# A change to a kernel

A Trainium2 kernel in raw Bass. Each change is traced through the code before it is run; then its result is given, and at the end why.

## The inputs

From the reference program:

~~~python
kernel_name = 'mk_decoder_postln_d1_seqx_r8_1d619e'
~~~

The reference program's inputs, by name, type and shape:

~~~text
x: float32 [4, 256, 128]
ctx_1024: float32 [4, 256, 128]
L0_attn_w_qkv: float32 [128, 384]
L0_attn_b_qkv: float32 [384]
L0_attn_w_out: float32 [128, 128]
L0_attn_b_out: float32 [128]
L0_xattn_Wq: float32 [128, 128]
L0_xattn_bq: float32 [128]
L0_xattn_Wk: float32 [128, 128]
L0_xattn_bk: float32 [128]
L0_xattn_Wv: float32 [128, 128]
L0_xattn_bv: float32 [128]
L0_xattn_Wo: float32 [128, 128]
L0_xattn_bo: float32 [128]
L0_ffn_router_w: float32 [16, 128]
L0_ffn_gate_up_w: float32 [16, 128, 256]
L0_ffn_down_w: float32 [16, 128, 128]
L0_ffn_shared_gate_w: float32 [256, 128]
L0_ffn_shared_up_w: float32 [256, 128]
L0_ffn_shared_down_w: float32 [128, 256]
~~~

## The kernel

This version passes the check below. Parts that the changes do not touch are left out, as marked.

~~~python
from contextlib import ExitStack
import numpy as np
import concourse.bass as bass
from concourse import mybir
F32 = mybir.dt.float32
F32R = mybir.dt.float32r
BF16 = mybir.dt.bfloat16
U32 = mybir.dt.uint32
ALU = mybir.AluOpType
ACT = mybir.ActivationFunctionType
AX = mybir.AxisListType
B, S, D, H, HD = 4, 256, 128, 16, 8
WINDOW = 128
HALF = WINDOW // 2
N_TOK = B * S
P = 128
NT = S // P
E, TOP_K, F = 16, 2, 128
NSH = 2
NE = E + NSH
EPS = 1e-5
SCALE = float(HD) ** -0.5
BAND = P + HALF
MASKED = -1e30
NJ = 2 * B
NPART = 3
ZERO0, NM0 = 64, 96
KS_ROWS, KT_ROWS = 96, 99
AHEAD = 23
VW = 32
CH = 512
NC = N_TOK // CH
PT_RING, W_RING = 8, 8
W_AHEAD = 4
DOWN_LAG = 3
H_RING = DOWN_LAG + 1
GU_CH = 2 * 2 * F
MOE0 = NJ * H
EARLY0, EARLY_STEP, EARLY = 111, 2, 9
LAST = MOE0 + NC * NE - EARLY + 8
BQ, BK, BV, XQ, XQS, XK, XKS, XV = range(8)
WQ, WQS, WK, WKS, WV, WO = range(6)
def is_local(j):
    return j < B
def tasks_at(n):
    out = []
    for j in range(NJ):
        at = {"q": -40, "q_hi": -39, "q_mid": -38, "v": -29, "stack": -31} if is_local(j) else \
             {"v": -29, "q": -34, "q_hi": -33, "q_mid": -31, "stack": -30}
        at.update({"neg_max": H - AHEAD, "nm_turn": H - AHEAD + 3, "o_even": 10, "o_odd": 18,
                   "norm0": 20, "norm1": 22, "o_turn": 24, "proj": 26, "ln": 27, "y_turn": 29})
        if not is_local(j):
            at.update({"k": -48, "k_hi": -46, "k_mid": -44, "route": 31, "gates": 33, "w_turn": 36})
        if j == NJ - 1:
            at.update({"o_odd": 16, "norm0": 17, "norm1": 18, "o_turn": 19, "proj": 20, "ln": 20, "y_turn": 21,
                       "route": 22, "gates": 22, "w_turn": 23})
        out += [(name, j) for name, d in at.items() if n == H * j + d]
    return out
STEPS = range(-48, LAST)
A_TASKS = [t for n in STEPS for t in tasks_at(n) if t[0] in ("q", "k", "v", "nm_turn")]
K_ORDER = [j for n in STEPS for name, j in tasks_at(n) if name == ("q" if is_local(j) else "k")]
E_TASKS = [t for n in STEPS for t in tasks_at(n) if t[0] in ("norm0", "norm1", "o_turn", "proj", "y_turn", "route",
                                                             "w_turn")]
def unit_step(m):
    return EARLY0 + EARLY_STEP * m if m < EARLY else MOE0 + m - EARLY
def unit_at(n):
    found = [m for m in range(EARLY) if unit_step(m) == n] if n < MOE0 else [n - MOE0 + EARLY]
    return found[0] if found else None
def weigh_step(g):
    return 4 * g + 6 if g < 4 * NJ - 1 else MOE0
ROUTED_LAST = H * (NJ - 1) + 22
def expert_order(i):
    return (E + i) if i < NSH else i - NSH
def decoder_layer(nc, t, scratch_parts, scratch_w, out):
    ctx = ExitStack()
    with ctx:
        def sb(name, shape, dt=F32):
            return ctx.enter_context(nc.sbuf_tensor(name, shape, dt))
        def sem(name):
            return ctx.enter_context(nc.semaphore(name))
        def bank(name):
            return ctx.enter_context(nc.psum_tensor(name, [P, 512], F32))
# ... lines 83 to 102 left out
        parts = [sb("q_parts", [P, NPART, S], BF16), sb("k_parts", [P, NPART, S], BF16)]
        q_stack = [sb(f"q_stack{i}", [P, H, S], BF16) for i in range(3)]
        k_stack = [sb(f"k_stack{i}", [P, H, S], BF16) for i in range(3)]
        v_ones = [sb(f"v_ones{i}", [P, NT, H, VW]) for i in range(3)]
        row_max = [sb(f"row_max{i}", [P, NT, H]) for i in range(2)]
        nm_rest = sb("nm_rest", [P, 2, NT, H])
        nm = sb("nm", [P, NT, NPART, H], BF16)
        nm_t = sb("nm_t", [NPART * H, S], BF16)
        probs = sb("probs", [P, PT_RING, NT * S])
        oT = sb("oT", [P, 4, S])
        denom = sb("denom", [P, H])
# ... lines 114 to 117 left out
        var_eps, rstd = sb("var_eps", [P, NT]), sb("rstd", [P, NT])
        y1, y1_res = sb("y1", [P, B * NT, D]), sb("y1_res", [P, B * NT, D])
        y1T = sb("y1T", [P, N_TOK])
        y2 = sb("y2", [P, B * NT, D])
        y2T = sb("y2T", [P, N_TOK])
        y2T_hi, y2T_lo = sb("y2T_hi", [P, N_TOK], F32R), sb("y2T_lo", [P, N_TOK], F32R)
        logits = sb("logits", [P, NT, E])
        top, top_at = sb("top", [P, NT, 8]), sb("top_at", [P, NT, 8], U32)
        top_f = sb("top_f", [P, NT, 8])
        gate_e, gate_s = sb("gate_e", [P, NT, TOP_K]), sb("gate_s", [P, NT, TOP_K])
        pick = sb("pick", [P, NT, E])
        w_full = sb("w_full", [P, NT, E])
        wT = sb("wT", [E, S])
        w_bc = [stack[:, :, :].rearrange("p h s -> p (h s)").bitcast(F32).rearrange("p (a n) -> p a n", n=CH)[:, i]
                for stack in (q_stack[0], k_stack[0]) for i in range(W_RING // 2)]
        spare = q_stack[2][:, :, :].rearrange("p h s -> p (h s)").bitcast(F32).rearrange("p (a b c) -> p a b c",
                                                                                          a=2, b=2)
        silu, h_raw = spare[:, 0], spare[:, 1]
        h_w = sb("h_w", [P, H_RING, CH])
        spare = k_stack[2][:, 0:8, :].rearrange("p h s -> p (h s)").bitcast(F32).rearrange("p (a n d) -> p a n d",
                                                                                          a=2, d=D)
        z3, y3 = spare[:, 0], spare[:, 1]
        stats3, mean_var3 = sb("stats3", [P, 4, 6]), sb("mean_var3", [P, 4, 2])
        var_eps3, rstd3 = sb("var_eps3", [P, 4]), sb("rstd3", [P, 4])
        half_neg3 = sb("half_neg3", [P, 4])
        ps_s = [bank("ps_s0"), bank("ps_s1")]
        ps_t = [bank("ps_t0"), bank("ps_t1")]
        ps_o = [bank("ps_o0"), bank("ps_o1")]
        ps_a, ps_e = bank("ps_a"), bank("ps_e")
        ld_first, ld_v, ld_cross, ld_tok = sem("ld_first"), sem("ld_v"), sem("ld_cross"), sem("ld_tok")
        masks_ready = sem("masks_ready")
        ld_gu, ld_down = [sem("ld_gu0"), sem("ld_gu1")], sem("ld_down")
        rows_zero = [sem(f"rows_zero{i}") for i in range(3)]
        ones_fixed, cols_fixed = sem("ones_fixed"), sem("cols_fixed")
        res_ready = sem("res_ready")
        a_filled, e_filled = sem("a_filled"), sem("e_filled")
        roped = [sem("q_roped"), sem("k_roped")]
        full_ready = [sem("q_full_ready"), sem("k_full_ready")]
        hi_ready = [sem("q_hi"), sem("k_hi")]
        rest_ready = [sem("q_rest_ready"), sem("k_rest_ready")]
# ... lines 158 to 165 left out
        t_scored, exp_done = sem("t_scored"), sem("exp_done")
        pv_done, o_out = sem("pv_done"), sem("o_out")
        o_norm, o_turned, z_ready = sem("o_norm"), sem("o_turned"), sem("z_ready")
        var_ready, rstd_ready, y_ready = sem("var_ready"), sem("rstd_ready"), sem("y_ready")
        yT_ready, y2_split = sem("yT_ready"), sem("y2_split")
        y1_res_ready = sem("y1_res_ready")
        logits_ready = sem("logits_ready")
        top_ready, gate_exp, w_ready, wT_ready = sem("top_ready"), sem("gate_exp"), sem("w_ready"), sem("wT_ready")
        w_scr = sem("w_scr")
        w_bc_ready = [sem(f"w_bc_ready{i}") for i in range(W_RING)]
        gu_split = sem("gu_split")
        gu_done, silu_done, gu_read = sem("gu_done"), sem("silu_done"), sem("gu_read")
        h_ready, down_done = sem("h_ready"), sem("down_done")
        var3_ready, rstd3_ready, y3_ready = sem("var3_ready"), sem("rstd3_ready"), sem("y3_ready")
        stored = sem("stored")
        dve_step = sem("dve_step")
        pool_step = sem("pool_step")
        def tok(b):
            return slice(b * S, (b + 1) * S)
        def a_turn(name, j):
            return A_TASKS.index((name, j))
        def e_turn(name, j):
            return E_TASKS.index((name, j))
        def turn_of(side, j):
            return K_ORDER.index(j) if side else j
        def q_cols(j, kt):
            return (HALF * kt, BAND) if is_local(j) else (0, S)
        def routed(m):
            return (m // NE) * E + max(0, m % NE - NSH)
        def gu_banks(m):
            return ps_s if m < EARLY or (m - EARLY) % 2 else ps_t
        def banks_before(m):
            return m - 1 if m < EARLY else (None, EARLY - 1)[m - EARLY] if m < EARLY + 2 else m - 2
        def down_bank(c):
            return ps_o[1] if c else ps_a
        def zero_rows(stack):
            return stack[ZERO0:96, :, :].bitcast(U32)
        block = ctx.enter_context(nc.Block())
        @block.sync
        def _(sp):
            sp.dma_start(w_attn[:, 0:2], t["w_attn"][:, 0:2]).then_inc(ld_first, 16)
            sp.dma_start(xT[:, tok(0)], t["xT"][:, tok(0)]).then_inc(ld_first, 16)
            sp.dma_start(bias[:], t["bias"]).then_inc(ld_first, 16)
            sp.dma_start(w_attn[:, 2:4], t["w_attn"][:, 2:4]).then_inc(ld_v, 16)
            sp.dma_start(xT[:, S:N_TOK], t["xT"][:, S:N_TOK]).then_inc(ld_tok, 16)
            sp.dma_start(x_tok[:], t["x"].rearrange("(n p) d -> p n d", p=P)).then_inc(ld_tok, 16)
            sp.dma_start(out_bias[:], t["out_bias"].partition_broadcast(P)).then_inc(ld_tok, 16)
            def write_parts(side, j):
                sp.wait_ge(lo_ready[side], turn_of(side, j) + 1)
                sp.wait_ge(mid_ready[side], turn_of(side, j) + 1)
                sp.dma_start(scratch_parts[j, side].rearrange("a p t -> p a t"),
                             parts[side][:, :, :]).then_inc(scr_written[side], 16)
            def read_stack(side, j):
# ... lines 219 to 223 left out
                src = scratch_parts[j, side].rearrange("a (d h) t -> a d (h t)", d=HD)
                dst = (q_stack, k_stack)[side][j % 3][0:NPART * NPART * HD].rearrange("p h t -> p (h t)")
                if side == 0:
                    sp.dma_start(dst, src.rearrange("a d n -> (a d) n").partition_broadcast(NPART)
                                 ).then_inc(stacked[side][j % 3], 16)
                else:
# ... lines 230 to 233 left out
            for n in STEPS:
                for name, j in tasks_at(n):
# ... lines 236 to 244 left out
                    if name == "stack" and j == 1:
# ... lines 246 to 249 left out
                        sp.dma_start(w_down[:], t["w_down"]).then_inc(ld_down, 16)
                        sp.dma_start(w_router[:], t["w_router"]).then_inc(ld_down, 16)
                        sp.dma_start(iota[:], t["iota"]).then_inc(ld_down, 16)
                if n % 8 == 2 and 0 <= n // 8 < NE // 2:
                    k = n // 8
                    if k >= 2:
                        sp.wait_ge(gu_split, 2 * (k - 1))
                    sp.dma_start(w_gu[:, k % 2, :], t["w_gu"][:, k * GU_CH:(k + 1) * GU_CH]).then_inc(ld_gu[k % 2], 16)
                unit = unit_at(n)
                if unit is not None:
                    for m in (range(W_AHEAD) if unit == 0 else [unit + W_AHEAD - 1]):
                        if m >= NC * NE or m % NE < NSH:
                            continue
                        r = routed(m)
                        c = m // NE
                        sp.wait_ge(w_scr, 16 * 2 * (c + 1))
                        if r == 0:
                            sp.wait_ge(t_scored, H * (NJ - 1))
                        if r >= W_RING:
                            prev = r - W_RING
                            sp.wait_ge(h_ready, prev + 1)
                        sp.dma_start(w_bc[r % W_RING],
                                     scratch_w[expert_order(m % NE), c * CH:(c + 1) * CH].partition_broadcast(P)
                                     ).then_inc(w_bc_ready[r % W_RING], 16)
                    for c in range(NC):
                        if unit == NE * (c + 1) + DOWN_LAG + 4:
                            sp.wait_ge(y3_ready, c + 1)
                            sp.dma_start(out[c * CH:(c + 1) * CH, :].rearrange("(n p) d -> p n d", p=P),
                                         y3[:]).then_inc(stored, 16)
            sp.wait_ge(stored, 16 * NC)
        @block.tensor
        def _(pe):
            def first_scores(j, i):
                unit = H * j + i
                qt, pair = i // 8, i % 8
                k0, width = q_cols(j, qt)
                dst = ps_s[unit % 2]
                if i == 0:
                    pe.wait_ge(stacked[0][j % 3], 16 * (j // 3 + 1))
                    pe.wait_ge(stacked[1][j % 3], 16 * NPART * (j // 3 + 1))
                if unit >= 2:
                    pe.wait_ge(max_ready, unit - 1)
                if is_local(j):
                    if unit == 0:
                        pe.wait_ge(masks_ready, 3)
                    pe.matmul(dst[:, 0:2 * width],
                              ident_b[:, :],
                              band[:, qt * BAND:(qt + 1) * BAND].unsqueeze(1).to_broadcast([P, 2, BAND]),
                              start=True, stop=False, skip_group_check=True)
                for k in range(2):
                    h = 2 * pair + k
                    last = pe.matmul(dst[:, k * width:(k + 1) * width],
                                     q_stack[j % 3][0:KS_ROWS, h, qt * P:(qt + 1) * P],
                                     k_stack[j % 3][0:KS_ROWS, h, k0:k0 + width],
                                     start=not is_local(j), stop=True, skip_group_check=True)
                last.then_inc(s_scored, 1)
            def second_scores(j, h):
# ... lines 307 to 312 left out
                if unit >= 2:
                    pe.wait_ge(exp_done, unit - 1)
                width = q_cols(j, 0)[1]
                if is_local(j):
# ... lines 317 to 325 left out
            def weigh_values(j, g):
# ... lines 327 to 329 left out
                if g % 2 == 0 and j >= 1:
                    pe.wait_ge(o_out, 2 * (j - 1) + g // 2 + 1)
                for kt in range(NT):
                    q0, width = q_cols(j, kt)
# ... lines 334 to 355 left out
            def turn_e(name, j):
                k = e_turn(name, j)
                if k:
# ... lines 359 to 367 left out
                    elif last == "y_turn":
                        pe.wait_ge(y2_split, i - B + 1)
                    elif last == "route":
                        pe.wait_ge(logits_ready, i - B + 1)
                    else:
                        pe.wait_ge(wT_ready, i - B + 1)
            def task(name, j):
# ... lines 375 to 408 left out
                elif name in ("norm0", "norm1"):
                    turn_e(name, j)
                    qt = int(name[-1])
                    pe.wait_ge(o_out, 2 * j + 2)
                    for g in range(4):
                        last = pe.transpose(ps_e[:, g * P:(g + 1) * P], oT[:, g, qt * P:(qt + 1) * P], ident[:, :])
# ... lines 415 to 427 left out
                elif name == "y_turn":
                    turn_e(name, j)
                    pe.wait_ge(y_ready, j + 1)
                    y = y1 if is_local(j) else y2
                    for qt in range(NT):
                        last = pe.transpose(ps_e[:, qt * P:(qt + 1) * P], y[:, b * NT + qt, :], ident[:, :])
                    last.then_inc(e_filled, 1)
                elif name == "route":
# ... lines 436 to 439 left out
                    for qt in range(NT):
                        at = b * S + qt * P
                        last = pe.matmul(ps_e[:, qt * E:(qt + 1) * E], y2T[:, at:at + P], w_router[:, :],
                                         start=True, stop=True)
                    last.then_inc(e_filled, 1)
                elif name == "w_turn":
                    turn_e(name, j)
                    pe.wait_ge(w_ready, b + 1)
                    for qt in range(NT):
                        last = pe.transpose(ps_e[0:E, qt * P:(qt + 1) * P], w_full[:, qt, :], ident[:, :])
                    last.then_inc(e_filled, 1)
            def gate_up(m):
                c, e = m // NE, expert_order(m % NE)
                if m == 0:
                    pe.wait_ge(gu_split, 2 * NE // 2)
                    pe.wait_ge(max_ready, NJ * H)
                if m == EARLY:
                    pe.wait_ge(exp_done, NJ * H)
                if m % NE == 0:
                    pe.wait_ge(y2_split, 2 * (c + 1))
                if banks_before(m) is not None:
                    pe.wait_ge(gu_read, banks_before(m) + 1)
                for k, dst in enumerate(gu_banks(m)):
                    col = (2 * e + k) * F
                    for i, (w, y) in enumerate(((w_gu_hi, y2T_hi), (w_gu_hi, y2T_lo), (w_gu_lo, y2T_hi))):
                        last = pe.matmul(dst[:, :], w[:, col:col + F], y[:, c * CH:(c + 1) * CH],
                                         start=(i == 0), stop=(i == 2))
                last.then_inc(gu_done, 1)
            def down(m):
                c, e = m // NE, expert_order(m % NE)
                if e < E:
                    pe.wait_ge(h_ready, routed(m) + 1)
                else:
                    pe.wait_ge(gu_read, m + 1)
                if m == 0:
                    pe.wait_ge(ld_down, 48)
                if m == 0:
                    pe.wait_ge(nm_turned, NJ)
                if m == NE:
                    pe.wait_ge(o_out, 2 * NJ)
                for k in range(CH // P):
                    last = pe.matmul(down_bank(c)[:, k * D:(k + 1) * D], h_w[:, m % H_RING, k * P:(k + 1) * P],
                                     w_down[:, e, :],
                                     start=(m % NE == 0 and k == 0), stop=(m % NE == NE - 1),
                                     skip_group_check=True)
                last.then_inc(down_done, 1)
            def keep_warm(products):
                pe.wait_ge(masks_ready, 3)
                for _ in range(products):
                    pe.matmul(ps_t[0][:, 0:NT * BAND], ident_b[:, :], band[:, :], start=True, stop=True,
                              skip_group_check=True)
            for n in STEPS:
                if n == -AHEAD:
                    keep_warm(24)
                if 0 <= n < MOE0:
                    second_scores(n // H, n % H)
                if 0 <= n + AHEAD < MOE0:
                    first_scores((n + AHEAD) // H, (n + AHEAD) % H)
                m = unit_at(n)
                if m is not None and m < NC * NE and n >= MOE0:
                    gate_up(m)
                for g in range(4 * NJ):
                    if weigh_step(g) == n:
                        weigh_values(g // 4, g % 4)
                for name, j in tasks_at(n):
                    task(name, j)
                if m is not None and n < MOE0:
                    gate_up(m)
                if m is not None and DOWN_LAG <= m < NC * NE + DOWN_LAG:
                    down(m - DOWN_LAG)
        @block.vector
        def _(dve):
            chain = [0]
            def link(ins):
                chain[0] += 1
                ins.then_inc(dve_step, 1)
                dve.wait_ge(dve_step, chain[0])
            dve.memset(zero_rows(q_stack[0]), 0)
            dve.memset(zero_rows(k_stack[0]), 0).then_inc(rows_zero[0], 1)
            for i in range(3):
                dve.memset(k_stack[i][NM0:KT_ROWS, :, :].bitcast(U32), 0x3F803F80).then_inc(ones_fixed, 1)
            def maxima(j, i):
                unit = H * j + i
                qt, pair = i // 8, i % 8
                width = q_cols(j, 0)[1]
                dve.wait_ge(s_scored, unit + 1)
                if i == 0 and j >= 2:
                    dve.wait_ge(nm_ready, j - 1)
                dve.tensor_reduce(row_max[j % 2][:, qt, 2 * pair:2 * pair + 2],
                                  ps_s[unit % 2][:, 0:2 * width].rearrange("p (k w) -> p k w", k=2),
                                  AX.X, ALU.max).then_inc(max_ready, 1)
            def rope_side(side, j):
# ... lines 532 to 542 left out
                dve.scalar_tensor_tensor(rope[side][:, 1, :], ps_a[:, S:2 * S], bias[:, b0 + 1:b0 + 2], sin_t[:, :],
                                         ALU.add, ALU.mult).then_inc(roped[side], 1)
            def layer_norm_stats(src, st, mv, ve, tiles, ready):
                for k in range(tiles):
                    last = dve.bn_stats(st[:, k, :], src[:, k, :])
                link(last)
                for k in range(tiles):
                    last = dve.bn_aggr(mv[:, k, :], st[:, k, :])
                link(last)
                dve.tensor_scalar(ve[:, :], mv[:, :, 1], EPS, None, ALU.add).then_inc(ready, 1)
            def task(name, j):
                b = j % B
# ... lines 555 to 569 left out
                if name in ("norm0", "norm1"):
# ... lines 571 to 574 left out
                    ins = dve.tensor_tensor(o_tok[:, qt, :].rearrange("p (h c) -> p h c", c=HD), o[:, :, 0:HD],
                                            denom[:, :].unsqueeze(2).to_broadcast([P, H, HD]), ALU.mult)
                    ins.then_inc(o_norm, 1)
                if name == "proj":
                    dve.wait_ge(e_filled, e_turn(name, j) + 1)
# ... lines 580 to 585 left out
                    ins = dve.tensor_tensor(z[:, :, :].rearrange("p n d -> p (n d)"), ps_e[:, 0:NT * D],
                                            res[:, b * NT:(b + 1) * NT, :].rearrange("p n d -> p (n d)"), ALU.add)
                    ins.then_inc(z_ready, 1)
                    dve.wait_ge(z_ready, j + 1)
                    layer_norm_stats(z, stats, mean_var, var_eps, NT, var_ready)
# ... lines 591 to 598 left out
                if name == "y_turn" and not is_local(j):
                    dve.wait_ge(yT_ready, j + 1)
                    dve.tensor_tensor(y2T_lo[:, tok(b)], ps_e[:, 0:S], y2T_hi[:, tok(b)].bitcast(F32),
                                      ALU.subtract).then_inc(y2_split, 1)
                if name == "route":
                    dve.wait_ge(e_filled, e_turn(name, j) + 1)
                    ins = dve.tensor_copy(logits[:, :, :].rearrange("p n e -> p (n e)"), ps_e[:, 0:NT * E])
                    ins.then_inc(logits_ready, 1)
                    dve.wait_ge(logits_ready, b + 1)
                    for k in range(NT):
# ... lines 609 to 611 left out
                    for k in range(NT):
                        last = dve.max_index(top_at[:, k, :], top[:, k, :], logits[:, k, :])
                    link(last)
                    link(dve.tensor_copy(top_f[:, :, :], top_at[:, :, :]))
                if name == "gates":
                    dve.wait_ge(gate_exp, b + 1)
                    link(dve.tensor_scalar(gate_s[:, :, :], gate_e[:, :, :], 1.0, None, ALU.add))
                    link(dve.reciprocal(gate_s[:, :, :], gate_s[:, :, :]))
                    for k in range(NT):
                        last = dve.tensor_scalar(pick[:, k, :], iota[:, :], top_f[:, k, 0:1], gate_s[:, k, 0:1],
                                                 ALU.is_equal, ALU.mult)
                    link(last)
                    if b >= 1:
                        dve.wait_ge(e_filled, e_turn("w_turn", j - 1) + 1)
                    for k in range(NT):
                        last = dve.tensor_scalar(w_full[:, k, :], iota[:, :], top_f[:, k, 1:2], gate_s[:, k, 1:2],
                                                 ALU.is_equal, ALU.mult)
                    link(last)
                    dve.tensor_tensor(w_full[:, :, :], w_full[:, :, :], pick[:, :, :], ALU.add).then_inc(w_ready, 1)
            def hidden(m):
                e = expert_order(m % NE)
                gate_bank, up_bank = gu_banks(m)
                dve.wait_ge(silu_done, m + 1)
                if e >= E and m >= H_RING:
                    dve.wait_ge(down_done, m - H_RING + 1)
                if m >= 2 and routed(m - 1):
                    dve.wait_ge(h_ready, routed(m - 1))
                dst = h_raw[:, m % 2, :] if e < E else h_w[:, m % H_RING, :]
                if unit_step(m) > ROUTED_LAST:
                    ins = dve.tensor_tensor(dst, silu[:, m % 2, :], up_bank[:, :], ALU.mult)
                else:
                    link(dve.scalar_tensor_tensor(silu[:, m % 2, :], silu[:, m % 2, :], 1.0, gate_bank[:, :],
                                                  ALU.add, ALU.mult))
                    ins = dve.scalar_tensor_tensor(dst, silu[:, m % 2, :], 0.5, up_bank[:, :], ALU.mult, ALU.mult)
                ins.then_inc(gu_read, 1)
            def gated(m):
                if expert_order(m % NE) < E:
                    r = routed(m)
                    dve.wait_ge(gu_read, m + 1)
                    dve.wait_ge(w_bc_ready[r % W_RING], 16 * (r // W_RING + 1))
                    if m >= H_RING:
                        dve.wait_ge(down_done, m - H_RING + 1)
                    dve.tensor_tensor(h_w[:, m % H_RING, :], h_raw[:, m % 2, :], w_bc[r % W_RING],
                                      ALU.mult).then_inc(h_ready, 1)
            def last_norm_stats(c):
                dve.wait_ge(down_done, NE * (c + 1))
                if c:
                    dve.wait_ge(y3_ready, c)
                link(dve.tensor_tensor(z3[:, :, :].rearrange("p n d -> p (n d)"), down_bank(c)[:, :],
                                       y2[:, 4 * c:4 * c + 4, :].rearrange("p n d -> p (n d)"), ALU.add))
                layer_norm_stats(z3, stats3, mean_var3, var_eps3, 4, var3_ready)
            def last_norm(c):
                dve.wait_ge(rstd3_ready, c + 1)
                if c:
                    dve.wait_ge(stored, 16 * c)
                for k in range(4):
                    last = dve.tensor_scalar(y3[:, k, :], z3[:, k, :], mean_var3[:, k, 0:1], rstd3[:, k:k + 1],
                                             ALU.subtract, ALU.mult)
                last.then_inc(y3_ready, 1)
            for n in STEPS:
                if 0 <= n + AHEAD < MOE0:
                    maxima((n + AHEAD) // H, (n + AHEAD) % H)
                for name, j in tasks_at(n):
                    task(name, j)
                m = unit_at(n)
                if m is not None and m < NC * NE:
                    hidden(m)
                if m is not None and 1 <= m <= NC * NE:
                    gated(m - 1)
                for c in range(NC):
                    if m == NE * (c + 1) + DOWN_LAG:
                        last_norm_stats(c)
                    if m == NE * (c + 1) + DOWN_LAG + 1:
                        last_norm(c)
        @block.scalar
        def _(act):
            def exponentials(j, h):
                unit = H * j + h
                width = NT * q_cols(j, 0)[1]
                act.wait_ge(t_scored, unit + 1)
                if unit >= PT_RING:
                    act.wait_ge(pv_done, (unit - PT_RING) // 4 + 1)
                act.activation(probs[:, unit % PT_RING, 0:width], ps_t[unit % 2][:, 0:width], ACT.Exp,
                               scale=SCALE).then_inc(exp_done, 1)
            def hi_part(side, j):
                k = turn_of(side, j)
                act.wait_ge(full_ready[side], k + 1)
                if k:
                    act.wait_ge(scr_written[side], 16 * k)
                act.activation(parts[side][:, 0, :], full[side][:, :], ACT.Copy).then_inc(hi_ready[side], 1)
            def mid_part(side, j):
                act.wait_ge(rest_ready[side], turn_of(side, j) + 1)
                act.activation(parts[side][:, 1, :], rest[side][:, :], ACT.Copy).then_inc(mid_ready[side], 1)
            def task(name, j):
                b = j % B
                if name == "q" and is_local(j):
                    act.wait_ge(a_filled, a_turn(name, j) + 1)
                    for side in (0, 1):
                        if j:
                            act.wait_ge(rest_ready[side], turn_of(side, j))
                        ins = act.activation(full[side][:, :], ps_a[:, side * S:(side + 1) * S], ACT.Identity,
                                             bias=bias[:, BQ + side:BQ + side + 1])
                        ins.then_inc(full_ready[side], 1)
                if name == "q_hi":
                    for side in ((0, 1) if is_local(j) else (0,)):
# ... lines 717 to 733 left out
                if name == "nm_turn":
# ... lines 735 to 740 left out
                    if j >= 3:
                        act.wait_ge(t_scored, H * (j - 2))
                    act.dma_start(q_stack[j % 3][NM0:KT_ROWS, :, :], nm_t[:, :]).then_inc(nm_stacked[j % 2], 16)
                if name in ("o_even", "o_odd"):
                    k = int(name == "o_odd")
                    act.wait_ge(pv_done, 4 * j + 2 * k + 2)
                    if j and k == 0:
                        act.wait_ge(e_filled, e_turn("norm1", j - 1) + 1)
                    act.activation(oT[:, 2 * k:2 * k + 2, :].rearrange("p g s -> p (g s)"), ps_o[k][:, :],
                                   ACT.Copy).then_inc(o_out, 1)
                if name == "o_turn":
                    act.wait_ge(e_filled, e_turn(name, j) + 1)
                    col = BV if is_local(j) else XV
                    act.activation(oT_n[:, :], ps_e[:, 0:S], ACT.Identity,
                                   bias=bias[:, col:col + 1]).then_inc(o_turned, 1)
                if name == "y_turn":
                    act.wait_ge(e_filled, e_turn(name, j) + 1)
# ... lines 758 to 762 left out
                if name == "route":
                    act.wait_ge(top_ready, b + 1)
                    act.activation(gate_e[:, :, :], top[:, :, 0:TOP_K], ACT.Exp, scale=-1.0).then_inc(gate_exp, 1)
                if name == "w_turn":
                    act.wait_ge(e_filled, e_turn(name, j) + 1)
                    if b:
                        act.wait_ge(w_scr, 16 * b)
                    act.activation(wT[:, :], ps_e[0:E, 0:S], ACT.Copy).then_inc(wT_ready, 1)
                    act.wait_ge(wT_ready, b + 1)
                    act.dma_start(scratch_w[:, tok(b)], wT[:]).then_inc(w_scr, 16)
            def gate(m):
                act.wait_ge(gu_done, m + 1)
                if m == 0:
                    act.wait_ge(t_scored, H * (NJ - 2))
                if m >= 2:
                    act.wait_ge(gu_read, m - 1)
                gate_bank = gu_banks(m)[0]
                if unit_step(m) > ROUTED_LAST:
                    act.activation(silu[:, m % 2, :], gate_bank[:, :], ACT.Silu).then_inc(silu_done, 1)
                else:
                    act.activation(silu[:, m % 2, :], gate_bank[:, :], ACT.Tanh, scale=0.5).then_inc(silu_done, 1)
            for n in STEPS:
                if n == -16:
                    act.memzero(zero_rows(q_stack[2]))
                    act.memzero(zero_rows(k_stack[2])).then_inc(rows_zero[2], 1)
                if 0 <= n < MOE0:
                    exponentials(n // H, n % H)
                for name, j in tasks_at(n):
                    task(name, j)
                m = unit_at(n)
                if m is not None and m < NC * NE:
                    gate(m)
        @block.gpsimd
        def _(pool):
            for m in (ident_b, ident):
                pool.memset(m[:], 0.0).then_inc(pool_step, 1)
# ... lines 799 to 813 left out
            pool.memset(half_neg[:], -0.5)
            pool.memset(half_neg3[:], -0.5).then_inc(pool_step, 1)
            pool.wait_ge(pool_step, 6)
            pool.memset(zero_rows(q_stack[1]), 0).then_inc(pool_step, 1)
            pool.memset(zero_rows(k_stack[1]), 0).then_inc(rows_zero[1], 1)
            pool.wait_ge(pool_step, 7)
            pool.wait_ge(rows_zero[1], 1)
            def fix_columns(i):
                pool.memset(v_ones[i][:, :, :, HD + 1:VW], 0.0)
                pool.memset(v_ones[i][:, :, :, HD:HD + 1], 1.0).then_inc(cols_fixed, 1)
            def split(side, j):
                k = turn_of(side, j)
                pool.wait_ge(hi_ready[side], k + 1)
                if k:
                    pool.wait_ge(lo_ready[side], k)
                    pool.wait_ge(mid_ready[side], k)
                pool.tensor_tensor(rest[side][:, :], full[side][:, :], parts[side][:, 0, :],
                                   ALU.subtract).then_inc(rest_ready[side], 1)
            def lo_part(side, j):
                pool.wait_ge(mid_ready[side], turn_of(side, j) + 1)
                pool.wait_ge(rest_ready[side], turn_of(side, j) + 1)
                pool.tensor_tensor(parts[side][:, 2, :], rest[side][:, :], parts[side][:, 1, :],
                                   ALU.subtract).then_inc(lo_ready[side], 1)
            def sum_rope(side, j):
                pool.wait_ge(roped[side], j - B + 1)
                pool.wait_ge(rest_ready[side], turn_of(side, j))
                pool.tensor_tensor(full[side][:, :], rope[side][:, 0, :], rope[side][:, 1, :],
                                   ALU.add).then_inc(full_ready[side], 1)
            def task(name, j):
                b = j % B
# ... lines 844 to 862 left out
                if name == "y_turn" and is_local(j):
                    pool.wait_ge(y_ready, j + 1)
                    pool.tensor_tensor(y1_res[:, b * NT:(b + 1) * NT, :], y1[:, b * NT:(b + 1) * NT, :],
                                       out_bias[:, 1, :].unsqueeze(1).to_broadcast([P, NT, D]),
                                       ALU.add).then_inc(y1_res_ready, 1)
            def split_weights(k):
                cols = slice(k * GU_CH, (k + 1) * GU_CH)
                pool.wait_ge(ld_gu[k % 2], 16 * (k // 2 + 1))
                pool.tensor_scalar(w_gu_hi[:, cols], w_gu[:, k % 2, :], 1.0, 0.0, ALU.mult,
                                   ALU.add).then_inc(gu_split, 1)
                pool.wait_ge(gu_split, 2 * k + 1)
                pool.tensor_tensor(w_gu_lo[:, cols], w_gu[:, k % 2, :], w_gu_hi[:, cols].bitcast(F32),
                                   ALU.subtract).then_inc(gu_split, 1)
            for n in STEPS:
                if n in (-30, -18, -12):
                    fix_columns((-30, -18, -12).index(n))
                if n == -8:
                    pool.wait_ge(ld_tok, 48)
                    pool.tensor_tensor(x_tok[:, :, :], x_tok[:, :, :],
                                       out_bias[:, 0, :].unsqueeze(1).to_broadcast([P, B * NT, D]),
                                       ALU.add).then_inc(res_ready, 1)
                    pool.wait_ge(pool_step, 6)
                for name, j in tasks_at(n):
# ... lines 886 to 888 left out
                for c in range(NC):
                    if unit_at(n) == NE * (c + 1) + DOWN_LAG:
                        pool.wait_ge(var3_ready, c + 1)
                        if c:
                            pool.wait_ge(y3_ready, c)
# ... lines 894 to 897 left out
    def by_dim(w):
        return w.reshape(w.shape[:-1] + (H, HD)).swapaxes(-1, -2).reshape(w.shape)
    def swap_halves(w):
        s = w.shape
        return by_dim(w.reshape(s[:-1] + (H, 2, HD // 2))[..., ::-1, :].reshape(s))
# ... lines 903 to 923 left out
def _tables():
    inv_freq = (1.0 / 10000.0 ** (np.arange(0, HD, 2, dtype=np.float32) / np.float32(HD))).astype(np.float32)
    angle = np.arange(S, dtype=np.float32)[None, :] * inv_freq[:, None]
    cos, sin = np.cos(angle).astype(np.float32), np.sin(angle).astype(np.float32)
    return {
        "cos": np.repeat(np.concatenate([cos, cos]), H, axis=0),
        "sin": np.repeat(np.concatenate([-sin, sin]), H, axis=0),
        "iota": np.tile(np.arange(E, dtype=np.float32), (P, 1)),
    }
def kernel(**inputs):
# ... lines 934 to 938 left out
    t = {n: nc.dram_tensor(n + "_dram", a.shape, _mybir.dt.from_np(a.dtype), kind="ExternalInput").ap()
         for n, a in arrays.items()}
    scratch_parts = nc.dram_tensor("scratch_parts", [NJ, 2, NPART, P, S], _mybir.dt.bfloat16).ap()
    scratch_w = nc.dram_tensor("scratch_w", [E, N_TOK], _mybir.dt.float32).ap()
    out = nc.dram_tensor("out_dram", [N_TOK, D], _mybir.dt.float32, kind="ExternalOutput").ap()
# ... lines 944 to 947 left out
~~~

## The check

Each version is built for the chip and then run in the instruction-level simulator with its race detector on. The run must end, and the outputs must be finite and agree with the reference within bounds. A version can fail by a data race, a semaphore race, a deadlock, NaN or inf, wrong values, a read of memory that it has not written, or a refusal by the build. The simulator fills memory that was never written with NaN and refuses most reads of bytes that still belong to an earlier tile.

## Change 1, to the kernel above

~~~diff
--- before.py
+++ after.py
@@ -28,15 +28,16 @@
 KS_ROWS, KT_ROWS = 96, 99
 AHEAD = 23
 VW = 32
-CH = 512
+CH = S
+CT = CH // P
 NC = N_TOK // CH
-PT_RING, W_RING = 8, 8
-W_AHEAD = 4
-DOWN_LAG = 3
-H_RING = DOWN_LAG + 1
+PT_RING, W_RING = 8, 16
+W_AHEAD = 6
+DOWN_LAG = 4
+H_RING = DOWN_LAG + 2
 GU_CH = 2 * 2 * F
 MOE0 = NJ * H
-EARLY0, EARLY_STEP, EARLY = 111, 2, 9
+EARLY0, EARLY_STEP, EARLY = 106, 1, 22
 LAST = MOE0 + NC * NE - EARLY + 8
 BQ, BK, BV, XQ, XQS, XK, XKS, XV = range(8)
 WQ, WQS, WK, WKS, WV, WO = range(6)
@@ -130,16 +131,16 @@
         wT = sb("wT", [E, S])
         w_bc = [stack[:, :, :].rearrange("p h s -> p (h s)").bitcast(F32).rearrange("p (a n) -> p a n", n=CH)[:, i]
                 for stack in (q_stack[0], k_stack[0]) for i in range(W_RING // 2)]
-        spare = q_stack[2][:, :, :].rearrange("p h s -> p (h s)").bitcast(F32).rearrange("p (a b c) -> p a b c",
+        spare = q_stack[2][:, 0:8, :].rearrange("p h s -> p (h s)").bitcast(F32).rearrange("p (a b c) -> p a b c",
                                                                                           a=2, b=2)
         silu, h_raw = spare[:, 0], spare[:, 1]
         h_w = sb("h_w", [P, H_RING, CH])
-        spare = k_stack[2][:, 0:8, :].rearrange("p h s -> p (h s)").bitcast(F32).rearrange("p (a n d) -> p a n d",
+        spare = k_stack[2][:, 0:4, :].rearrange("p h s -> p (h s)").bitcast(F32).rearrange("p (a n d) -> p a n d",
                                                                                           a=2, d=D)
         z3, y3 = spare[:, 0], spare[:, 1]
-        stats3, mean_var3 = sb("stats3", [P, 4, 6]), sb("mean_var3", [P, 4, 2])
-        var_eps3, rstd3 = sb("var_eps3", [P, 4]), sb("rstd3", [P, 4])
-        half_neg3 = sb("half_neg3", [P, 4])
+        stats3, mean_var3 = sb("stats3", [P, CT, 6]), sb("mean_var3", [P, CT, 2])
+        var_eps3, rstd3 = sb("var_eps3", [P, CT]), sb("rstd3", [P, CT])
+        half_neg3 = sb("half_neg3", [P, CT])
         ps_s = [bank("ps_s0"), bank("ps_s1")]
         ps_t = [bank("ps_t0"), bank("ps_t1")]
         ps_o = [bank("ps_o0"), bank("ps_o1")]
@@ -192,12 +193,15 @@
             return (HALF * kt, BAND) if is_local(j) else (0, S)
         def routed(m):
             return (m // NE) * E + max(0, m % NE - NSH)
-        def gu_banks(m):
-            return ps_s if m < EARLY or (m - EARLY) % 2 else ps_t
-        def banks_before(m):
-            return m - 1 if m < EARLY else (None, EARLY - 1)[m - EARLY] if m < EARLY + 2 else m - 2
-        def down_bank(c):
-            return ps_o[1] if c else ps_a
+        def gu_bank(m):
+            return ps_s[m % 2] if m < EARLY else (ps_t + ps_s)[(m - EARLY) % 4]
+        def bank_before(m):
+            before = [k for k in range(m) if gu_bank(k) is gu_bank(m)]
+            return before[-1] if before else None
+        def gate_up_of(m):
+            return gu_bank(m)[:, 0:CH], gu_bank(m)[:, CH:2 * CH]
+        def down_out(c):
+            return (ps_a[:, 0:CT * D], ps_a[:, CT * D:2 * CT * D], ps_o[1][:, 0:CT * D], ps_o[0][:, 0:CT * D])[c]
         def zero_rows(stack):
             return stack[ZERO0:96, :, :].bitcast(U32)
         block = ctx.enter_context(nc.Block())
@@ -262,7 +266,7 @@
                             continue
                         r = routed(m)
                         c = m // NE
-                        sp.wait_ge(w_scr, 16 * 2 * (c + 1))
+                        sp.wait_ge(w_scr, 16 * (c + 1))
                         if r == 0:
                             sp.wait_ge(t_scored, H * (NJ - 1))
                         if r >= W_RING:
@@ -272,7 +276,7 @@
                                      scratch_w[expert_order(m % NE), c * CH:(c + 1) * CH].partition_broadcast(P)
                                      ).then_inc(w_bc_ready[r % W_RING], 16)
                     for c in range(NC):
-                        if unit == NE * (c + 1) + DOWN_LAG + 4:
+                        if unit == NE * (c + 1) + DOWN_LAG + 3:
                             sp.wait_ge(y3_ready, c + 1)
                             sp.dma_start(out[c * CH:(c + 1) * CH, :].rearrange("(n p) d -> p n d", p=P),
                                          y3[:]).then_inc(stored, 16)
@@ -456,14 +460,14 @@
                 if m == EARLY:
                     pe.wait_ge(exp_done, NJ * H)
                 if m % NE == 0:
-                    pe.wait_ge(y2_split, 2 * (c + 1))
-                if banks_before(m) is not None:
-                    pe.wait_ge(gu_read, banks_before(m) + 1)
-                for k, dst in enumerate(gu_banks(m)):
+                    pe.wait_ge(y2_split, c + 1)
+                if bank_before(m) is not None:
+                    pe.wait_ge(gu_read, bank_before(m) + 1)
+                for k, dst in enumerate(gate_up_of(m)):
                     col = (2 * e + k) * F
                     for i, (w, y) in enumerate(((w_gu_hi, y2T_hi), (w_gu_hi, y2T_lo), (w_gu_lo, y2T_hi))):
-                        last = pe.matmul(dst[:, :], w[:, col:col + F], y[:, c * CH:(c + 1) * CH],
-                                         start=(i == 0), stop=(i == 2))
+                        last = pe.matmul(dst, w[:, col:col + F], y[:, c * CH:(c + 1) * CH],
+                                         start=(i == 0), stop=(i == 2), skip_group_check=True)
                 last.then_inc(gu_done, 1)
             def down(m):
                 c, e = m // NE, expert_order(m % NE)
@@ -475,10 +479,10 @@
                     pe.wait_ge(ld_down, 48)
                 if m == 0:
                     pe.wait_ge(nm_turned, NJ)
-                if m == NE:
+                if m == 2 * NE:
                     pe.wait_ge(o_out, 2 * NJ)
-                for k in range(CH // P):
-                    last = pe.matmul(down_bank(c)[:, k * D:(k + 1) * D], h_w[:, m % H_RING, k * P:(k + 1) * P],
+                for k in range(CT):
+                    last = pe.matmul(down_out(c)[:, k * D:(k + 1) * D], h_w[:, m % H_RING, k * P:(k + 1) * P],
                                      w_down[:, e, :],
                                      start=(m % NE == 0 and k == 0), stop=(m % NE == NE - 1),
                                      skip_group_check=True)
@@ -630,7 +634,7 @@
                     dve.tensor_tensor(w_full[:, :, :], w_full[:, :, :], pick[:, :, :], ALU.add).then_inc(w_ready, 1)
             def hidden(m):
                 e = expert_order(m % NE)
-                gate_bank, up_bank = gu_banks(m)
+                gate, up = gate_up_of(m)
                 dve.wait_ge(silu_done, m + 1)
                 if e >= E and m >= H_RING:
                     dve.wait_ge(down_done, m - H_RING + 1)
@@ -638,11 +642,11 @@
                     dve.wait_ge(h_ready, routed(m - 1))
                 dst = h_raw[:, m % 2, :] if e < E else h_w[:, m % H_RING, :]
                 if unit_step(m) > ROUTED_LAST:
-                    ins = dve.tensor_tensor(dst, silu[:, m % 2, :], up_bank[:, :], ALU.mult)
+                    ins = dve.tensor_tensor(dst, silu[:, m % 2, :], up, ALU.mult)
                 else:
-                    link(dve.scalar_tensor_tensor(silu[:, m % 2, :], silu[:, m % 2, :], 1.0, gate_bank[:, :],
+                    link(dve.scalar_tensor_tensor(silu[:, m % 2, :], silu[:, m % 2, :], 1.0, gate,
                                                   ALU.add, ALU.mult))
-                    ins = dve.scalar_tensor_tensor(dst, silu[:, m % 2, :], 0.5, up_bank[:, :], ALU.mult, ALU.mult)
+                    ins = dve.scalar_tensor_tensor(dst, silu[:, m % 2, :], 0.5, up, ALU.mult, ALU.mult)
                 ins.then_inc(gu_read, 1)
             def gated(m):
                 if expert_order(m % NE) < E:
@@ -657,14 +661,14 @@
                 dve.wait_ge(down_done, NE * (c + 1))
                 if c:
                     dve.wait_ge(y3_ready, c)
-                link(dve.tensor_tensor(z3[:, :, :].rearrange("p n d -> p (n d)"), down_bank(c)[:, :],
-                                       y2[:, 4 * c:4 * c + 4, :].rearrange("p n d -> p (n d)"), ALU.add))
-                layer_norm_stats(z3, stats3, mean_var3, var_eps3, 4, var3_ready)
+                link(dve.tensor_tensor(z3[:, :, :].rearrange("p n d -> p (n d)"), down_out(c),
+                                       y2[:, CT * c:CT * (c + 1), :].rearrange("p n d -> p (n d)"), ALU.add))
+                layer_norm_stats(z3, stats3, mean_var3, var_eps3, CT, var3_ready)
             def last_norm(c):
                 dve.wait_ge(rstd3_ready, c + 1)
                 if c:
                     dve.wait_ge(stored, 16 * c)
-                for k in range(4):
+                for k in range(CT):
                     last = dve.tensor_scalar(y3[:, k, :], z3[:, k, :], mean_var3[:, k, 0:1], rstd3[:, k:k + 1],
                                              ALU.subtract, ALU.mult)
                 last.then_inc(y3_ready, 1)
@@ -776,11 +780,10 @@
                     act.wait_ge(t_scored, H * (NJ - 2))
                 if m >= 2:
                     act.wait_ge(gu_read, m - 1)
-                gate_bank = gu_banks(m)[0]
                 if unit_step(m) > ROUTED_LAST:
-                    act.activation(silu[:, m % 2, :], gate_bank[:, :], ACT.Silu).then_inc(silu_done, 1)
+                    act.activation(silu[:, m % 2, :], gate_up_of(m)[0], ACT.Silu).then_inc(silu_done, 1)
                 else:
-                    act.activation(silu[:, m % 2, :], gate_bank[:, :], ACT.Tanh, scale=0.5).then_inc(silu_done, 1)
+                    act.activation(silu[:, m % 2, :], gate_up_of(m)[0], ACT.Tanh, scale=0.5).then_inc(silu_done, 1)
             for n in STEPS:
                 if n == -16:
                     act.memzero(zero_rows(q_stack[2]))
~~~

### Trace

1. The diff, hunk by hunk.
 - Constants: `CH` 512 to 256, `CT` = 2, `NC` 2 to 4, `W_RING` 16, `W_AHEAD` 6, `DOWN_LAG` 4, `H_RING` 6, `EARLY0, EARLY_STEP, EARLY` = 106, 1, 22.
 - SBUF views: `w_bc`, `silu`/`h_raw`, `z3`/`y3`, and the small norm tensors.
 - Banks: `gu_bank`, `bank_before` and `gate_up_of` put gate and up into halves of one bank. `down_out` gives chunks 0 and 1 the halves of `ps_a`, chunk 2 `ps_o[1]`, chunk 3 `ps_o[0]`.
 - SP: the `w_scr` wait becomes `16 * (c + 1)`; the store is at lag + 3.
 - PE: `y2_split` wait `c + 1`, bank waits, `skip_group_check`, and the `o_out` wait moves to `m == 2 * NE`.
 - DVE: `hidden`, `last_norm_stats` and `last_norm` use the new slices.
 - ACT: `gate` reads `gate_up_of(m)[0]`.

2. Step arithmetic. Units number 4*18 = 72. m = 0..21 fall at n = 106..127, and n = 128 gives m = 22. `LAST` = 128+72-22+8 = 186, so the last n is 185, which is m = 79. The last `down` is at m = 75, the last stats at 76, the norm at 77 and the store at 72+4+3 = 79. Every final action lies inside `STEPS`.

3. View sizes. `q_stack[0]` holds 16*256 bf16 = 8192 B = 2048 fp32 per partition, which makes 8 slots of 256; two stacks make 16 = `W_RING`. `q_stack[2][:, 0:8]` is 1024 fp32 = 2*2*256. `k_stack[2][:, 0:4]` is 512 fp32 = 2*2*128. `h_w` shrinks from 2048 to 1536 fp32. All fit.

4. Are the stack overlays free at the earlier start? Stack 2 last serves j = 5, whose second scores end at t_scored 96; `act.wait_ge(t_scored, H * (NJ - 2))` waits for 96 before `silu` is written. Stack 0 last serves j = 6, and SP waits for t_scored 112 before slot 0. Closed by those two waits.

5. Does SP waiting at n = 106 for t_scored 112 deadlock? DVE stops at n = 109 in `gated(2)`, which needs `w_bc_ready[0]`. PE reaches t_scored 112 at n = 111 in `second_scores(6, 15)`, first in that step. Before that, `gate_up(4)` at n = 110 needs gu_read 3, from `hidden(2)` at n = 108. `down(0)` needs gu_read 1 and nm_turned 8 (nm_turn of j = 7 is at n = 108). exp_done 110 comes from ACT at the start of n = 109. The y_turn of j = 5 at n = 109 uses DVE tasks issued before `gated(2)`. `down(2)`, the first to need h_ready, is at n = 112. No cycle appears in the printed lines; parts of `task` are left out.

6. Chunk readiness. Chunk c equals batch c. `gate_up(18)` at n = 124 needs y2_split 2, from y_turn j = 5 at n = 109. m = 36 at n = 142 needs 3, from n = 125. m = 54 at n = 160 needs 4, from n = 133. The w_bc prefetch for m = 20 is at n = 121 and needs w_scr 32, from w_turn j = 5 at n = 116; m = 56 at n = 157 needs 64, from n = 135. The `w_scr` DMAs are serialised by `act.wait_ge(w_scr, 16 * b)`, so the multiples are exact.

7. Rings. `gated(m)` waits for down_done m - 5, which is `down(m - 6)`, the previous owner of slot m % 6, issued by PE at step m - 2. The shared-expert `hidden(18)` waits for 13, the finish of `down(12)`, also slot 0. Slot r of `w_bc` is reloaded after h_ready r - 15. `silu[m % 2]` is protected by gu_read m - 1. All close.

8. Does gate survive the `start` of up in the same bank? The three gate products finish before up's first. The Trainium skill's PSUM page says that `first_mm` clears bits over the bank and not data, so the finished gate sum stays. ACT reads after gu_done, and DVE after silu_done. Reuse waits for `gu_read` of `bank_before`: m = 24 waits for unit 20 (ps_s[0]), m = 25 for 21 (ps_s[1]), m = 26 for 22 (ps_t[0]); m = 22 waits for exp_done 128. The gate/up banks are ordered.

9. Is `ps_a` ordered between chunk 0 and chunk 1? Chunk 0 ends with `down(17)` at PE step m = 21. Chunk 1 begins with `down(18)` at m = 22 and writes `ps_a[:, 256:512]`. DVE reads `ps_a[:, 0:256]` in `last_norm_stats(0)` at its m = 22, after `hidden(22)` and `gated(21)`, having waited `dve.wait_ge(down_done, NE * (c + 1))`, i.e. 18.
 What does PE wait for? `down(18)` has e = 16, so only gu_read 19; `down(19)` gu_read 20; `down(20)` h_ready 17, from `gated(20)`; `down(21)` h_ready 18, from `gated(21)`. Each of those DVE instructions precedes the stats read. The first PE wait that follows the read is `down(22)`, whose h_ready 19 comes from `gated(22)` at DVE step 23.

10. Could another wait order it? The gate_up calls between are 23 (ps_t[1], covered by exp_done), 24 (gu_read 21), 25 (gu_read 22) and 26 (gu_read 23, from `hidden(22)`), all before the stats read on DVE. In the other direction DVE waits only for down_done 18, not 19 or later. So `down(18)` to `down(21)` on PE and the read of chunk 0 are unordered.
 The columns are disjoint and data would survive the bit clear, but both are one bank on all four quadrants. The PSUM page states that a TensorE write and a VectorE read on one bank and quadrant collide even at disjoint columns, and that the chip does not arbitrate. The former `down_bank` had `ps_a` and `ps_o[1]` for its two chunks, so this sharing is new.

11. Remaining chunks. Chunk 1 is read from `ps_a` at m = 40 while PE writes chunk 2 into `ps_o[1]`; chunk 3 goes to `ps_o[0]`. `pe.wait_ge(o_out, 2 * NJ)` at m = 36 frees both `ps_o` banks. `y3` reuse waits for `stored` 16*c, and the store at lag + 3 follows the norm at lag + 1. These are ordered.

12. Values. Units with step at most 134 (m up to 28) use the tanh form, (tanh(g/2)+1)*g*0.5*up, the same function as Silu. `y2[:, 2c:2c+2]` and the `out` rows c*256 on agree. No wrong value appears.

13. Weighing. No deadlock, size fault or semaphore fault is found in the printed lines. The one fault is the `ps_a` bank shared by an unordered DVE read and PE writes at m = 22 to 25. It rests on missing synchronisation, so it exists on every schedule; the remaining doubt is whether the detector counts disjoint columns of one bank. The forecast is a PSUM bank conflict.

Verdict before the run: it fails with a data race (chance of passing: 35 in 100).

### Result

The version failed with a data race.

~~~text
PsumBankConflict: PSUM bank conflict (core 0): DVE READ(ps_a) and the earlier PE WRITE(ps_a) both use PSUM bank 6, partitions 0-31, and nothing orders them: the earlier instruction is PE instruction #1272 and engine DVE is only synchronized with PE instructions through #1258.
Prior Instruction I-2149 :  PE Matmult out=[dt.float32@ps_a_set+384:[[512, 128], [1, 128]]] in=[dt.float32@w_down_set+2176:[[2304, 128], [1, 128]], dt.float32@h_w_set+384:[[1536, 128], [1, 128]]] start_tensor_calc=False stop_tensor_calc=False tile_size=(128, 128) tile_position=(0, 0)  update:S[down_done]++1
Current Instruction I-3452 : DVE TensorTensor wait:S[down_done]>=18 out=[dt.float32@k_stack2_set:[[2048, 128], [1, 256]]] in=[dt.float32@ps_a_set:[[512, 128], [1, 256]], dt.float32@y2_set:[[1024, 128], [1, 256]]] op=AluOpType.add  update:S[dve_step]++1
~~~

## Trying a fix

Steps 9 and 10 found this: the earlier PE write, `ps_a` +384 with `w_down` +2176 and `h_w` +384, is `down(19)`, k = 1; the DVE read is `last_norm_stats(0)`, waiting `down_done` >= 18. Consecutive chunks need different banks, as before the change, and `ps_o[1]` must be free at chunk 1.

~~~diff
--- before.py
+++ after.py
@@ -202,5 +202,5 @@
             return gu_bank(m)[:, 0:CH], gu_bank(m)[:, CH:2 * CH]
         def down_out(c):
-            return (ps_a[:, 0:CT * D], ps_a[:, CT * D:2 * CT * D], ps_o[1][:, 0:CT * D], ps_o[0][:, 0:CT * D])[c]
+            return (ps_a, ps_o[1])[c % 2][:, 0:CT * D]
         def zero_rows(stack):
             return stack[ZERO0:96, :, :].bitcast(U32)
@@ -480,5 +480,5 @@
                 if m == 0:
                     pe.wait_ge(nm_turned, NJ)
-                if m == 2 * NE:
+                if m == NE:
                     pe.wait_ge(o_out, 2 * NJ)
                 for k in range(CT):
~~~

Chunks alternate `ps_a` and `ps_o[1]`. Chunk 2 reuses `ps_a` from `down(36)`; `down(22)` already waited for h_ready 19, after the chunk 0 read, and chunk 3 follows chunk 1's read likewise. The o_out 16 wait now falls at n = 128, after `weigh_values(7, 3)` on PE and with ACT's `o_odd` needing nothing later, so no cycle is expected. The left-out lines and a fault hidden behind the first remain the risk. Chance of passing: 87 in 100.

The patched version passed the check.

The run confirms that alternating `ps_a` and `ps_o[1]` with the earlier `o_out` wait passes; it tested no hunk alone and was not run on a chip. The patch cures the fault and keeps the smaller chunks. It gives up the split of `ps_a`, and `down(18)` now waits for ACT's last `o_odd`. A wait for `var3_ready` 1 before `down(18)` could have kept the halves instead (not run).

## Why change 1 failed

The rule comes from the message and the PSUM page: two engines that access one bank and quadrant at the same time collide, disjoint columns included. The earlier `down_bank` gave its two chunks different banks, so the read-out of one never met the matmuls of the next. A chip would be harmed if the accesses overlap: by the page a collision is not arbitrated and mostly corrupts the read (not run).

The trace in hindsight. Steps 9 and 10 decided it. Step 10 overreaches in "`down(18)` to `down(21)` on PE and the read of chunk 0 are unordered", as does step 9's "The first PE wait that follows the read is `down(22)`". Both skip the PE tasks. For j = 7, norm1 runs at n = 130 and o_turn at 131, before `down(20)` and `down(21)`. They likely wait for DVE's norm0 and norm1, issued after the stats at n = 128. Those waits are partly left out in `turn_e` and `task`, so only `down(18)` and `down(19)` are shown open. Step 13's "PE writes at m = 22 to 25" carries the same excess: only those at m = 22 and 23 are shown open. The message settles step 13's doubt about disjoint columns.

To carry over. When accumulators are packed two to a PSUM bank, check that the read-out of one is ordered with the matmuls of the other by bank and quadrant, since disjoint columns give no protection.
